# A change to a kernel

A Trainium2 kernel in Tile. Each change is traced through the code before it is run; then its result is given, and at the end why.

## The inputs

From the reference program:

~~~python
kernel_name = 'mk_conv_preact_d2_conv_nchw256_f8a961'
def setup_inputs(seed: int = 0):
    np.random.seed(seed)
    _w = jnp.asarray
    def _rec_inputs():
        import jax
        import jax.numpy as jnp
        _gk = jax.random.key(seed)
        x = -0.0002928 + 1 * jax.random.normal(jax.random.fold_in(_gk, 1), (4, 256, 64, 64), jnp.float32)
        return x
    x = _rec_inputs()
    def _L0_conv_setup():
        import jax, jax.numpy as jnp
        import numpy as np
        from jax import lax
        NUM_HEADS = 8
        HEAD_DIM = 32
        DIM = NUM_HEADS * HEAD_DIM
        SR = 2
        B, H, W = (4, 64, 64)
        key = jax.random.key(seed)
        ks = jax.random.split(key, 6)
        x = jax.random.normal(ks[0], (B, DIM, H, W), dtype=jnp.float32)
        Wq = jax.random.normal(ks[1], (DIM, DIM), dtype=jnp.float32) * (1.0 / np.sqrt(DIM))
        Wk = jax.random.normal(ks[2], (DIM, DIM, SR, SR), dtype=jnp.float32) * (1.0 / np.sqrt(DIM * SR * SR))
        Wv = jax.random.normal(ks[3], (DIM, DIM, SR, SR), dtype=jnp.float32) * (1.0 / np.sqrt(DIM * SR * SR))
        rel_h = jax.random.normal(ks[4], (1, NUM_HEADS, HEAD_DIM, 1, H // SR), dtype=jnp.float32)
        rel_w = jax.random.normal(ks[5], (1, NUM_HEADS, HEAD_DIM, W // SR, 1), dtype=jnp.float32)
        return {'x': x, 'Wq': Wq, 'Wk': Wk, 'Wv': Wv, 'rel_h': rel_h, 'rel_w': rel_w}
    _L0_conv_all = _L0_conv_setup()
    _L0_conv_in = {k: v for k, v in _L0_conv_all.items() if k in ('Wq', 'Wk', 'Wv', 'rel_h', 'rel_w', )}
    del _L0_conv_all
    def _L1_conv_setup():
        import jax, jax.numpy as jnp
        import numpy as np
        from jax import lax
        DIM = 256
        NUM_HEADS = 8
        AREA = 4
        HEAD_DIM = DIM // NUM_HEADS
        def _conv1x1(x, w, b):
            return jnp.einsum('bchw,oc->bohw', x, w) + b[None, :, None, None]
        def _dwconv7(x, w, b):
            y = lax.conv_general_dilated(x, w, window_strides=(1, 1), padding=[(3, 3), (3, 3)], dimension_numbers=('NCHW', 'OIHW', 'NCHW'), feature_group_count=x.shape[1])
            return y + b[None, :, None, None]
        key = jax.random.key(seed)
        ks = jax.random.split(key, 7)
        B, C, H, W = (4, DIM, 64, 64)
        x = jax.random.normal(ks[0], (B, C, H, W), dtype=jnp.float32)
        s = 0.02
        w_qkv = jax.random.normal(ks[1], (3 * C, C), dtype=jnp.float32) * s
        b_qkv = jnp.zeros((3 * C,), dtype=jnp.float32)
        w_pe = jax.random.normal(ks[2], (C, 1, 7, 7), dtype=jnp.float32) * s
        b_pe = jnp.zeros((C,), dtype=jnp.float32)
        w_proj = jax.random.normal(ks[3], (C, C), dtype=jnp.float32) * s
        b_proj = jnp.zeros((C,), dtype=jnp.float32)
        return {'x': x, 'w_qkv': w_qkv, 'b_qkv': b_qkv, 'w_pe': w_pe, 'b_pe': b_pe, 'w_proj': w_proj, 'b_proj': b_proj}
    _L1_conv_all = _L1_conv_setup()
    _L1_conv_in = {k: v for k, v in _L1_conv_all.items() if k in ('w_qkv', 'b_qkv', 'w_pe', 'b_pe', 'w_proj', 'b_proj', )}
    del _L1_conv_all
    return {
        "x": x,
        "L0_conv_Wq": _L0_conv_in["Wq"],
        "L0_conv_Wk": _L0_conv_in["Wk"],
        "L0_conv_Wv": _L0_conv_in["Wv"],
        "L0_conv_rel_h": _L0_conv_in["rel_h"],
        "L0_conv_rel_w": _L0_conv_in["rel_w"],
        "L1_conv_w_qkv": _L1_conv_in["w_qkv"],
        "L1_conv_b_qkv": _L1_conv_in["b_qkv"],
        "L1_conv_w_pe": _L1_conv_in["w_pe"],
        "L1_conv_b_pe": _L1_conv_in["b_pe"],
        "L1_conv_w_proj": _L1_conv_in["w_proj"],
        "L1_conv_b_proj": _L1_conv_in["b_proj"],
    }
~~~

## The kernel

This version passes the check below. Parts that the changes do not touch are left out, as marked.

~~~python
from contextlib import ExitStack
import concourse.bass as bass
import concourse.tile as tile
from concourse import mybir
# ... lines 5 to 10 stand in the diff
P = 128
B, C, HH, WW = 4, 256, 64, 64
N = HH * WW
CT = C // P
NH, HD = 8, 32
NAREA = 4
TA = N // NAREA
RA = HH // NAREA
# ... lines 19 to 35 stand in the diff
    wq0: bass.AP,
    wk0: bass.AP,
    wv0: bass.AP,
    relh: bass.AP,
    relw: bass.AP,
    wqkv: bass.AP,
    bqkv: bass.AP,
    wpe: bass.AP,
    bpe: bass.AP,
    wproj: bass.AP,
    bproj: bass.AP,
    out: bass.AP,
# ... lines 48 to 66 stand in the diff
    wqkv_sb = const.tile([P, CT, 3, C], FP, name="wqkv_sb")
    wp_sb = const.tile([P, CT, C], FP, name="wp_sb")
    S.dma_start(wk0_sb, wk0.rearrange("(t p) k o -> p t k o", p=P))
    S.dma_start(wv0_sb, wv0.rearrange("(t p) k o -> p t k o", p=P))
    S.dma_start(wq0_sb, wq0.rearrange("(t p) o -> p t o", p=P))
    relh_sb = const.tile([P, CT, 32], FP, name="relh_sb")
    relw_sb = const.tile([P, CT, 32], FP, name="relw_sb")
    S.dma_start(relh_sb, relh.rearrange("(t p) j -> p t j", p=P))
    S.dma_start(relw_sb, relw.rearrange("(t p) j -> p t j", p=P))
    G.dma_start(wqkv_sb, wqkv.rearrange("(t p) k o -> p t k o", p=P))
    G.dma_start(wp_sb, wproj.rearrange("(t p) o -> p t o", p=P))
    wpe_sb = const.tile([P, CT, 49], FP, name="wpe_sb")
    G.dma_start(wpe_sb, wpe.rearrange("(t p) k -> p t k", p=P))
    bqkv_sb = const.tile([P, 3, CT], FP, name="bqkv_sb")
    G.dma_start(bqkv_sb, bqkv.rearrange("k (t p) -> p k t", p=P))
    bpe_sb = const.tile([P, CT], FP, name="bpe_sb")
    G.dma_start(bpe_sb, bpe.rearrange("(t p) -> p t", p=P))
    bproj_sb = const.tile([P, CT], FP, name="bproj_sb")
    G.dma_start(bproj_sb, bproj.rearrange("(t p) -> p t", p=P))
    bv_row = const.tile([1, C], FP, name="bv_row")
# ... lines 87 to 89 left out
    gmat = const.tile([P, P // 8, 8], FP, name="gmat")
    G.memset(gmat, 0.125)
    G.affine_select(
        out=gmat, in_=gmat, compare_op=ALU.is_ge, fill=0.0, base=0,
        pattern=[[-8, P // 8], [0, 8]], channel_multiplier=1,
    )
    G.affine_select(
        out=gmat, in_=gmat, compare_op=ALU.is_ge, fill=0.0, base=7,
        pattern=[[8, P // 8], [0, 8]], channel_multiplier=-1,
    )
    gmat = gmat.rearrange("p g e -> p (g e)")
    neghalf = const.tile([P, CT], FP, name="neghalf")
# ... lines 102 to 104 left out
    def ps_small(name):
        return psum.tile([P, CH], FP, tag="m", name=name, bufs=1)
    def ps_wide(name):
        return psum.tile([P, 2, CH], FP, tag="s", name=name, bufs=3)
    def ps_any(name, wide):
        return ps_wide(name)[:, 0, :] if wide else ps_small(name)
    bv_bc = const.tile([P, C], FP, name="bv_bc")
    bv_ps = ps_small("bv_ps")
    T.matmul(bv_ps[:, :C], lhsT=ones_row, rhs=bv_row, start=True, stop=True)
    V.tensor_copy(bv_bc, bv_ps[:, :C])
    def stats_tile(name):
        return pool.tile([P, CT, 2 * NAREA, 6], FP, tag="st", name=name, bufs=2)
    def add_stats(st, xt, a, half):
        for t in range(CT):
            V.bn_stats(out=st[:, t, 2 * a + half, :], in_=xt[:, t, half * CH : (half + 1) * CH])
    def group_stats(st, name):
        mv = pool.tile([P, CT, 2], FP, tag="mv", name=f"mv_{name}", bufs=2)
# ... lines 122 to 125 left out
        mean = pool.tile([P, CT], FP, tag="gmean", name=f"gmean_{name}", bufs=2)
        V.tensor_copy(mean, mean_ps[:, :CT])
        dev = pool.tile([P, CT], FP, tag="dev", name=f"dev_{name}", bufs=2)
# ... lines 129 to 133 left out
        var = pool.tile([P, CT], FP, tag="gvar", name=f"gvar_{name}", bufs=2)
        V.tensor_scalar_add(var, var_ps[:, :CT], EPS)
        rstd = pool.tile([P, CT], FP, tag="rstd", name=f"rstd_{name}", bufs=2)
        G.tensor_tensor(rstd, var, neghalf, ALU.pow)
        return mean, rstd
    def normed(xtiles, mean, rstd, r0, r1, name):
        h = pool.tile([P, CT, RP * WW], FP, tag="h", name=f"h_{name}", bufs=2)
        for a in range(NAREA):
            lo, hi = max(r0, a * RA), min(r1, (a + 1) * RA)
            if lo < hi:
                for t in range(CT):
                    V.tensor_scalar(
                        h[:, t, (lo - r0) * WW : (hi - r0) * WW],
                        xtiles[a][:, t, (lo - a * RA) * WW : (hi - a * RA) * WW],
                        mean[:, t : t + 1], rstd[:, t : t + 1],
                        ALU.subtract, ALU.mult,
                    )
        return h
    def pair_tiles(tag, cols, bufs, name):
        return [pool.tile([P, cols], FP, tag=tag, name=f"{name}_{s}", bufs=bufs) for s in range(2)]
    def k_tiles(name):
        tiles = pair_tiles("k", MK, 6, name)
        for kt in tiles:
            G.memset(kt[32:33, :], 1.0)
            G.memset(kt[96:97, :], 1.0)
        return tiles
    def v_tile(name):
        v = pool.tile([P, NKT, NH // 2, 3, HD], FP, tag="v", name=name, bufs=2)
        for kt in range(NKT):
            G.memset(v[:, kt, :, 1, :], 1.0)
        return v
# ... lines 165 to 176 left out
    def project_heads(tiles, cols, w, h, hcols, bias, name, wide=False):
        ps = ps_any(name, wide)
# ... lines 179 to 181 left out
    def max_item(u, n):
        qt, half = n // 2, n % 2
# ... lines 184 to 196 left out
        V.tensor_reduce(u.nm, u.mx, AX.X, ALU.max, negate=True)
    def max_rows(u):
        ps = ps_small("nm_rows")
# ... lines 200 to 207 left out
    def probs(u, kt):
        s = ps_wide("s_exp")
        for i in range(2):
            rows = slice(64 * i, 64 * i + 33)
# ... lines 212 to 216 left out
        S.activation(p, s, AF.Exp, scale=SCALE)
        return p
    def weighted(u, av, kt, p):
        for i in range(2):
            T.matmul(
                av[64 * i : 64 * i + 64, :], lhsT=u.v[:, kt, 2 * u.qd + i, u.s : u.s + 2, :],
                rhs=p[:, i, :], start=(kt == 0), stop=(kt == NKT - 1),
            )
    def divide(u, av):
        rc = pool.tile([P, CH], FP, tag="rc", name="rc", bufs=2)
        for i in range(2):
            o = slice(64 * i + 32 * u.s, 64 * i + 32 * u.s + 32)
            d = slice(64 * i + 32 - 32 * u.s, 64 * i + 64 - 32 * u.s)
            V.reciprocal(rc[o, :], av[d, :])
# ... lines 231 to 237 stand in the diff
        open_unit(units[0])
        for n in range(8):
            max_item(units[0], n)
        max_join(units[0])
        max_rows(units[0])
        for ui, u in enumerate(units):
            nx = units[ui + 1] if ui + 1 < len(units) else None
            u.v, u.att = u.v_of(), u.att_of()
            av = psum.tile([P, CH], FP, tag="av", name="av", bufs=1)
            todo = side.get(ui, [])
            done = 0
            before = None
            for j in range(NKT):
# ... lines 251 to 260 left out
                if before is not None:
                    weighted(u, av, j - 1, before)
                before = p
                upto = (len(todo) * (j + 1)) // NKT
                for f in todo[done:upto]:
                    f()
                done = upto
            weighted(u, av, NKT - 1, before)
            divide(u, av)
# ... lines 270 to 284 stand in the diff
                for u in range(2):
                    V.tensor_scalar(
                        taps[:, t, u].rearrange("p w (i j) -> p w i j", j=32), pixels[:, t, u],
# ... lines 288 to 294 stand in the diff
                        ps, lhsT=wk0_sb[:, t, 2 * u + w, qd * P : (qd + 1) * P],
                        rhs=taps[:, t, u, w], start=(n == 0), stop=(n == 7),
                    )
                kp = pool.tile([P, CH], FP, tag="rc", name="kp", bufs=2)
                kp = kp[:, :256].rearrange("p (i j) -> p i j", j=32)
                V.tensor_add(kp, ps.rearrange("p (i j) -> p i j", j=32), relh_sb[:, qd : qd + 1, :].to_broadcast([P, 8, 32]))
                for i in range(4):
                    rows = slice(32 * i, 32 * i + 32)
                    dst = ks[qd][i % 2][64 * (i // 2) : 64 * (i // 2) + 32, a * 256 : (a + 1) * 256]
                    V.tensor_add(
                        dst.rearrange("p (i j) -> p i j", j=32), kp[rows],
# ... lines 306 to 312 stand in the diff
                        ps, lhsT=taps[:, t, u, w, m * P : (m + 1) * P],
# ... lines 314 to 333 stand in the diff
            xc = xs[a][:, :, half * CH : (half + 1) * CH]
            G.tensor_tensor(xc, xc, atts[c], ALU.add)
        def finish(c):
            add_stats(st1, xs[c // 2], c // 2, c % 2)
        ngroups = 16
        groups = [
            lambda g=g: (qs[g], ks[g % 2], lambda: v, lambda: att_of(g // 2)) for g in range(ngroups)
        ]
        side = {u: [] for u in range(2 * ngroups)}
        for a in range(1, NAREA):
            side[8 * a - 4].append(lambda a=a: make_h(a))
        for g in range(1, ngroups):
            side[2 * g - 2].append(lambda g=g: make_q(g))
        for c in range(7):
            side[4 * c + 4].append(lambda c=c: add_residual(c))
            side[4 * c + 5].append(lambda c=c: finish(c))
        make_h(0)
        make_q(0, True)
        attend(groups, side)
# ... lines 353 to 387 stand in the diff
                        ps[:, n * C : (n + 1) * C], lhsT=hs[a][:, t, own(a, (2 * m + n) * P, P)],
                        rhs=wqkv_sb[:, t, 2, :], start=(t == 0), stop=(t == CT - 1),
                    )
            for n in range(2):
                V.tensor_add(
                    vs[a][:, 2 * m + n, :, 0::2, :], by_head_pairs(ps[:, n * C : (n + 1) * C]),
                    by_head_pairs(bv_bc),
# ... lines 395 to 407 stand in the diff
                        rhs=hs[a][:, tt, (lo - r0) * WW : (hi - r0) * WW],
                        start=(tt == 0), stop=(tt == CT - 1),
                    )
                at = lo - (a * RA - HALO)
                S.activation(
                    pad[:, at : at + hi - lo, HALO : HALO + WW],
                    ps[:, :n].rearrange("p (r w) -> p r w", w=WW),
                    AF.Identity, bias=bqkv_sb[:, 2, t : t + 1],
                )
        def tap(a, n):
# ... lines 418 to 424 stand in the diff
            if n == 0:
                V.tensor_scalar(acc[0], src[0], w[0], bpe_sb[:, 0:1], ALU.mult, ALU.add)
                S.activation(acc[1], src[1], AF.Identity, bias=bpe_sb[:, 1:2], scale=w[1])
                return
            V.scalar_tensor_tensor(acc[0], src[0], w[0], acc[0], ALU.mult, ALU.add)
            tmp = pool.tile([P, TA], FP, tag="tmp", name="tmp", bufs=2)
            S.activation(tmp.rearrange("p (r w) -> p r w", w=WW), src[1], AF.Copy, scale=w[1])
# ... lines 432 to 447 stand in the diff
                        start=(t == 0), stop=(t == CT - 1),
                    )
# ... lines 450 to 456 stand in the diff
                qs[g], ks[g // 4, g % 2], lambda: vs[g // 4], lambda: att_of(g // 2)
            )
            for g in range(ngroups)
        ]
        side = {u: [] for u in range(2 * ngroups)}
        for a in range(NAREA):
            u0 = 8 * a
            if a > 0:
                side[u0 - 4].append(lambda a=a: make_h(a))
# ... lines 466 to 475 left out
        for a in range(NAREA):
            u0 = 8 * a
            for t in range(CT):
                side[u0 + 1].append(lambda a=a, t=t: make_pad(a, t))
            for n in range(49):
                side[u0 + 2 + n // 10].append(lambda a=a, n=n: tap(a, n))
        make_h(0)
        for half in range(2):
            make_k(0, 0, half, True)
        make_q(0, True)
# ... lines 486 to 498 stand in the diff
):
    import numpy as np
    import concourse.bacc as bacc
    from concourse.bass_utils import run_bass_kernel_spmd
    given = {
        "x": np.asarray(x).reshape(B, C, N),
        "wq0": np.asarray(L0_conv_Wq).T,
        "wk0": np.asarray(L0_conv_Wk).transpose(1, 2, 3, 0).reshape(C, 4, C),
        "wv0": np.asarray(L0_conv_Wv).transpose(1, 2, 3, 0).reshape(C, 4, C),
# ... lines 508 to 518 left out
    args = [
        nc.dram_tensor(f"in_{k}", v.shape, mybir.dt.from_np(v.dtype), kind="ExternalInput").ap()
        for k, v in given.items()
    ]
    args.append(nc.dram_tensor("out_0", (B, C, N), FP, kind="ExternalOutput").ap())
# ... lines 524 to 527 left out
~~~

## The check

Each version is built for the chip and then run in the instruction-level simulator with its race detector on. The run must end, and the outputs must be finite and agree with the reference within bounds. A version can fail by a data race, a semaphore race, a deadlock, NaN or inf, wrong values, a read of memory that it has not written, or a refusal by the build. The simulator fills memory that was never written with NaN and refuses most reads of bytes that still belong to an earlier tile. Tile gives a tile its slot at its first write; tiles of one tag take their slots in the order in which the code first writes them, while other ready work may be reordered; a deadlock over slots is found when the kernel is built.

## Change 1, to the kernel above

~~~diff
--- before.py
+++ after.py
@@ -5,6 +5,7 @@
 from concourse.masks import make_identity
 from concourse._compat import with_exitstack
 FP = mybir.dt.float32
+I32 = mybir.dt.int32
 AF = mybir.ActivationFunctionType
 ALU = mybir.AluOpType
 AX = mybir.AxisListType
@@ -19,17 +20,516 @@
 MK = 1024
 NKT = MK // P
 CH = 512
+NCH = N // CH
+RC = CH // WW
 HALO = 3
 PW = WW + 2 * HALO
 RP = RA + 2 * HALO
+NTAP = 49
 EPS = 1e-5
 SCALE = HD ** -0.5
 MAX_STEPS = [[0, 1], [2, 3], [4], [5], [6], [7], [], []]
-class Unit:
+LIMIT = 1e25
+BLOCKS = [("A", 0), ("A", 1), ("B", 0), ("A", 2), ("B", 1), ("A", 3), ("B", 2), ("B", 3)]
+UNITS = 2 * NCH
+@with_exitstack
+def direct_path(
+    ctx: ExitStack,
+    tc: tile.TileContext,
+    x: bass.AP,
+    wq0: bass.AP,
+    wk0: bass.AP,
+    wv0: bass.AP,
+    relh: bass.AP,
+    relw: bass.AP,
+    wqkv: bass.AP,
+    bqkv: bass.AP,
+    wpe: bass.AP,
+    bpe: bass.AP,
+    wproj: bass.AP,
+    bproj: bass.AP,
+    out: bass.AP,
+    bad: bass.AP,
+):
+    nc = tc.nc
+    V, S, G, T = nc.vector, nc.scalar, nc.gpsimd, nc.tensor
+    const = ctx.enter_context(tc.tile_pool(name="const", bufs=1))
+    pool = ctx.enter_context(tc.tile_pool(name="work", bufs=1))
+    psum = ctx.enter_context(tc.tile_pool(name="psum", bufs=1, space=bass.MemoryType.PSUM))
+    dram = ctx.enter_context(tc.tile_pool(name="dram", bufs=1, space=bass.MemoryType.DRAM))
+    xv = x.rearrange("b (t p) n -> b p t n", p=P)
+    ov = out.rearrange("b (t p) n -> b p t n", p=P)
+    xmid = [[dram.tile([P, CT, CH], FP, name=f"xmid_{b}_{c}") for c in range(NCH)] for b in range(B)]
+    conv = [[dram.tile([P, CT, CH], FP, name=f"conv_{b}_{c}") for c in range(NCH)] for b in range(B)]
+    def load_area(b, a):
+        xa = pool.tile([P, CT, TA], FP, tag="xa", name=f"xa_{b}_{a}", bufs=1)
+        nc.sync.dma_start(xa, xv[b][:, :, a * TA : (a + 1) * TA])
+        return xa
+    def chunk_tile(name):
+        return pool.tile([P, CT, CH], FP, tag="chunk", name=name, bufs=7)
+    def load_chunk(b, c, name):
+        xc = chunk_tile(f"{name}_{b}_{c}")
+        nc.sync.dma_start(xc, xv[b][:, :, c * CH : (c + 1) * CH])
+        return xc
+    first = [load_chunk(0, c, "xs") for c in range(4)]
+    wq0_sb = const.tile([P, CT, C], FP, name="wq0_sb")
+    wk0_sb = const.tile([P, CT, 4, C], FP, name="wk0_sb")
+    wv0_sb = const.tile([P, CT, 4, C], FP, name="wv0_sb")
+    wqkv_sb = const.tile([P, CT, 3, C], FP, name="wqkv_sb")
+    wp_sb = const.tile([P, CT, C], FP, name="wp_sb")
+    S.dma_start(wk0_sb, wk0.rearrange("(t p) k o -> p t k o", p=P))
+    S.dma_start(wv0_sb, wv0.rearrange("(t p) k o -> p t k o", p=P))
+    S.dma_start(wq0_sb, wq0.rearrange("(t p) o -> p t o", p=P))
+    relh_sb = const.tile([P, CT, 32], FP, name="relh_sb")
+    relw_sb = const.tile([P, CT, 32], FP, name="relw_sb")
+    S.dma_start(relh_sb, relh.rearrange("(t p) j -> p t j", p=P))
+    S.dma_start(relw_sb, relw.rearrange("(t p) j -> p t j", p=P))
+    G.dma_start(wqkv_sb, wqkv.rearrange("(t p) k o -> p t k o", p=P))
+    G.dma_start(wp_sb, wproj.rearrange("(t p) o -> p t o", p=P))
+    wpe_sb = const.tile([P, CT, NTAP], FP, name="wpe_sb")
+    G.dma_start(wpe_sb, wpe.rearrange("(t p) k -> p t k", p=P))
+    bqkv_sb = const.tile([P, 3, CT], FP, name="bqkv_sb")
+    G.dma_start(bqkv_sb, bqkv.rearrange("k (t p) -> p k t", p=P))
+    bpe_sb = const.tile([P, CT], FP, name="bpe_sb")
+    G.dma_start(bpe_sb, bpe.rearrange("(t p) -> p t", p=P))
+    bproj_sb = const.tile([P, CT], FP, name="bproj_sb")
+    G.dma_start(bproj_sb, bproj.rearrange("(t p) -> p t", p=P))
+    bv_row = const.tile([1, C], FP, name="bv_row")
+    G.dma_start(bv_row, bqkv[2:3, :])
+    gmat = const.tile([P, P // 8, 8], FP, name="gmat")
+    G.memset(gmat, 0.125)
+    G.affine_select(
+        out=gmat, in_=gmat, compare_op=ALU.is_ge, fill=0.0, base=0,
+        pattern=[[-8, P // 8], [0, 8]], channel_multiplier=1,
+    )
+    G.affine_select(
+        out=gmat, in_=gmat, compare_op=ALU.is_ge, fill=0.0, base=7,
+        pattern=[[8, P // 8], [0, 8]], channel_multiplier=-1,
+    )
+    gmat = gmat.rearrange("p g e -> p (g e)")
+    neghalf = const.tile([P, CT], FP, name="neghalf")
+    G.memset(neghalf, -0.5)
+    ones = const.tile([P, P], FP, name="ones")
+    G.memset(ones, 1.0)
+    sums = const.tile([P, 2, len(BLOCKS) * UNITS], FP, name="sums")
+    def ps_pair(name):
+        return psum.tile([P, 2, CH], FP, tag="s", name=name, bufs=3)
+    bv_bc = const.tile([P, C], FP, name="bv_bc")
+    bv_ps = ps_pair("bv_ps")
+    T.matmul(bv_ps[:, 0, :C], lhsT=ones[0:1, :], rhs=bv_row, start=True, stop=True)
+    V.tensor_copy(bv_bc, bv_ps[:, 0, :C])
+    plan = {}
+    def at(g, j, f):
+        g, j = g + int(j // NKT), int(j % NKT)
+        plan.setdefault((g, j), []).append(f)
+    stats, norms = {}, {}
+    def stats_of(key):
+        if key not in stats:
+            stats[key] = pool.tile([P, CT, NCH, 6], FP, tag="st", name=f"st_{key[0]}{key[1]}", bufs=3)
+        return stats[key]
+    def plan_norm(key, g, j):
+        name = f"{key[0]}{key[1]}"
+        mv = pool.tile([P, CT, 2], FP, tag="mv", name=f"mv_{name}", bufs=2)
+        mean = pool.tile([P, CT], FP, tag="gmean", name=f"gmean_{name}", bufs=3)
+        dev = pool.tile([P, CT], FP, tag="dev", name=f"dev_{name}", bufs=2)
+        var = pool.tile([P, CT], FP, tag="gvar", name=f"gvar_{name}", bufs=2)
+        rstd = pool.tile([P, CT], FP, tag="rstd", name=f"rstd_{name}", bufs=3)
+        norms[key] = (mean, rstd)
+        def aggregate():
+            for t in range(CT):
+                V.bn_aggr(out=mv[:, t, :], in_=stats[key][:, t].rearrange("p c s -> p (c s)"))
+        def means():
+            ps = ps_pair(f"gm_{name}")[:, 0, :CT]
+            T.matmul(ps, lhsT=gmat, rhs=mv[:, :, 0], start=True, stop=True)
+            V.tensor_copy(mean, ps)
+            V.tensor_sub(dev, mv[:, :, 0], mean)
+            V.tensor_mul(dev, dev, dev)
+            V.tensor_add(dev, dev, mv[:, :, 1])
+        def variances():
+            ps = ps_pair(f"gv_{name}")[:, 0, :CT]
+            T.matmul(ps, lhsT=gmat, rhs=dev, start=True, stop=True)
+            V.tensor_scalar_add(var, ps, EPS)
+            G.tensor_tensor(rstd, var, neghalf, ALU.pow)
+        at(g, j, aggregate)
+        at(g, j + 1, means)
+        at(g, j + 3, variances)
+    def normalize(key, dst, src, t):
+        mean, rstd = norms[key]
+        V.tensor_scalar(dst, src, mean[:, t : t + 1], rstd[:, t : t + 1], ALU.subtract, ALU.mult)
+    qs, ks, vs, atts = {}, {}, {}, {}
+    def k_tile(key):
+        ks[key] = pool.tile([P, MK], FP, tag="k", name="k_" + "_".join(map(str, key)), bufs=4)
+        return ks[key]
+    def v_tile(key):
+        vs[key] = pool.tile([P, NKT, C], FP, tag="v", name="v_" + "_".join(map(str, key)), bufs=2)
+        return vs[key]
+    def scores(unit, j):
+        q, k = unit[1](), unit[2]()
+        p = [pool.tile([P, 2, CH], FP, tag="p", name="p", bufs=5) for _ in range(2)]
+        pairs = [ps_pair("s"), ps_pair("s")]
+        for h in range(4):
+            rows = slice(HD * h, HD * h + HD)
+            T.matmul(
+                pairs[h // 2][:, h % 2, :], lhsT=k[rows, j * P : (j + 1) * P], rhs=q[rows, :],
+                start=True, stop=True,
+            )
+        for i in range(2):
+            S.activation(p[i], pairs[i], AF.Exp, scale=SCALE)
+        return p
+    def weighted(unit, j, p, sums_ps):
+        av, den = sums_ps
+        v = unit[3]()
+        for h in range(4):
+            T.matmul(
+                av[HD * h : HD * h + HD, :], lhsT=v[:, j, unit[0] * P + HD * h : unit[0] * P + HD * h + HD],
+                rhs=p[h // 2][:, h % 2, :], start=(j == 0), stop=(j == NKT - 1),
+            )
+        for h in range(4):
+            T.matmul(
+                den[HD * h : HD * h + HD, :], lhsT=ones[:, :HD],
+                rhs=p[h // 2][:, h % 2, :], start=(j == 0), stop=(j == NKT - 1),
+            )
+    def divide(g, unit, sums_ps):
+        av, den = sums_ps
+        av_sb = pool.tile([P, CH], FP, tag="av", name="av_sb", bufs=2)
+        den_sb = pool.tile([P, CH], FP, tag="den", name="den_sb", bufs=2)
+        rc = pool.tile([P, CH], FP, tag="rc", name="rc", bufs=1)
+        S.copy(av_sb, av)
+        S.activation(den_sb, den, AF.Copy, accum_out=sums[:, 0, g : g + 1])
+        V.reciprocal(rc, den_sb)
+        V.tensor_mul(unit[4]()[:, unit[0], :], av_sb, rc)
+        V.tensor_reduce(sums[:, 1, g : g + 1], rc, AX.X, ALU.add)
+    def att_of(key):
+        if key not in atts:
+            atts[key] = pool.tile([P, CT, CH], FP, tag="att", name="att_" + "_".join(map(str, key)), bufs=2)
+        return atts[key]
+    def plan_a(b, u, prep):
+        key = ("A", b)
+        areas = {}
+        seen = {}
+        def look(c):
+            seen[c] = first[c] if b == 0 and c < len(first) else load_chunk(b, c, "xs")
+        def add_stats(c):
+            for t in range(CT):
+                V.bn_stats(out=stats_of(key)[:, t, c, :], in_=seen[c][:, t, :])
+        taps = {}
+        def load(a):
+            areas[a] = load_area(b, a)
+        def make_taps(a):
+            h = pool.tile([P, CT, TA], FP, tag="h", name=f"taps_{b}_{a}", bufs=3)
+            taps[a] = h.rearrange("p t (u w n) -> p t u w n", u=2, w=2)
+            pixels = areas[a].rearrange("p t (i u j w) -> p t u w i j", u=2, w=2, j=32)
+            for t in range(CT):
+                for i in range(2):
+                    normalize(
+                        key, taps[a][:, t, i].rearrange("p w (i j) -> p w i j", j=32), pixels[:, t, i], t
+                    )
+        def make_k(a, qd):
+            if a == 0:
+                k_tile(("A", b, qd))
+            ps = ps_pair(f"k0ps_{b}_{a}_{qd}")[:, 0, :256]
+            for n in range(8):
+                t, i, w = n // 4, n // 2 % 2, n % 2
+                T.matmul(
+                    ps, lhsT=wk0_sb[:, t, 2 * i + w, qd * P : (qd + 1) * P],
+                    rhs=taps[a][:, t, i, w], start=(n == 0), stop=(n == 7),
+                )
+            kp = pool.tile([P, 8, 32], FP, tag="kp", name="kp", bufs=2)
+            V.tensor_add(
+                kp, ps.rearrange("p (i j) -> p i j", j=32), relh_sb[:, qd : qd + 1, :].to_broadcast([P, 8, 32])
+            )
+            V.tensor_add(
+                ks["A", b, qd][:, a * 256 : (a + 1) * 256].rearrange("p (i j) -> p i j", j=32), kp,
+                relw_sb[:, qd, 8 * a : 8 * a + 8].unsqueeze(2).to_broadcast([P, 8, 32]),
+            )
+        def make_v(a, m):
+            if a == 0 and m == 0:
+                v_tile(key)
+            ps = ps_pair(f"v0ps_{b}_{a}_{m}")[:, 0, :C]
+            for n in range(8):
+                t, i, w = n // 4, n // 2 % 2, n % 2
+                T.matmul(
+                    ps, lhsT=taps[a][:, t, i, w, m * P : (m + 1) * P],
+                    rhs=wv0_sb[:, t, 2 * i + w, :], start=(n == 0), stop=(n == 7),
+                )
+            S.copy(vs[key][:, 2 * a + m, :], ps)
+        for c in range(NCH):
+            at(prep + c // 2, 4 * (c % 2), lambda c=c: look(c))
+            at(prep + c // 2, 4 * (c % 2) + 3, lambda c=c: add_stats(c))
+        plan_norm(key, prep + 4, 1)
+        for a in range(NAREA):
+            g = prep + 5 + 2 * a
+            at(g - 1, 4, lambda a=a: load(a))
+            at(g, 2, lambda a=a: make_taps(a))
+            for qd in range(2):
+                at(g + 1, 1 + 4 * qd, lambda a=a, qd=qd: make_k(a, qd))
+            for m in range(2):
+                at(g + 2, 1 + 4 * m, lambda a=a, m=m: make_v(a, m))
+        xcs, hqs = {}, {}
+        def fetch(c):
+            xcs[c] = load_chunk(b, c, "xc")
+        def norm_chunk(c):
+            hqs[c] = chunk_tile(f"hq_{b}_{c}")
+            for t in range(CT):
+                normalize(key, hqs[c][:, t, :], xcs[c][:, t, :], t)
+        def make_q(c):
+            qs["A", b, c] = pool.tile([P, 2, CH], FP, tag="q", name=f"q0_{b}_{c}", bufs=2)
+            ps = ps_pair(f"q0ps_{b}_{c}")
+            for qd in range(2):
+                for t in range(CT):
+                    T.matmul(
+                        ps[:, qd, :], lhsT=wq0_sb[:, t, qd * P : (qd + 1) * P], rhs=hqs[c][:, t, :],
+                        start=(t == 0), stop=(t == CT - 1),
+                    )
+            S.copy(qs["A", b, c], ps)
+        def add_residual(c):
+            G.tensor_tensor(xcs[c], xcs[c], atts["A", b, c], ALU.add)
+        def store_chunk(c):
+            for t in range(CT):
+                V.bn_stats(out=stats_of(("B", b))[:, t, c, :], in_=xcs[c][:, t, :])
+            nc.sync.dma_start(xmid[b][c], xcs[c])
+        for c in range(NCH):
+            g = u + 2 * c
+            at(g - 2, 4, lambda c=c: fetch(c))
+            at(g - 1, 1, lambda c=c: norm_chunk(c))
+            at(g - 1, 4, lambda c=c: make_q(c))
+            at(g + 2, 3, lambda c=c: add_residual(c))
+            at(g + 2, 5, lambda c=c: store_chunk(c))
+        return [
+            (
+                n % 2,
+                lambda n=n: qs["A", b, n // 2][:, n % 2, :],
+                lambda n=n: ks["A", b, n % 2],
+                lambda: vs[key],
+                lambda n=n: att_of(("A", b, n // 2)),
+            )
+            for n in range(UNITS)
+        ]
+    def plan_b(b, u):
+        key = ("B", b)
+        hs = {}
+        def load(a):
+            hs[a] = pool.tile([P, CT, TA], FP, tag="h", name=f"h1_{b}_{a}", bufs=3)
+            for half in range(2):
+                nc.sync.dma_start(hs[a][:, :, half * CH : (half + 1) * CH], xmid[b][2 * a + half])
+        def norm(a):
+            for t in range(CT):
+                normalize(key, hs[a][:, t, :], hs[a][:, t, :], t)
+        def make_k(a, qd):
+            k = k_tile(("B", b, a, qd))
+            ps = ps_pair(f"k1ps_{b}_{a}_{qd}")
+            for half in range(2):
+                for t in range(CT):
+                    T.matmul(
+                        ps[:, half, :], lhsT=wqkv_sb[:, t, 1, qd * P : (qd + 1) * P],
+                        rhs=hs[a][:, t, half * CH : (half + 1) * CH], start=(t == 0), stop=(t == CT - 1),
+                    )
+            S.activation(
+                k.rearrange("p (h n) -> p h n", h=2), ps, AF.Identity, bias=bqkv_sb[:, 1, qd : qd + 1]
+            )
+        def make_v(a, half):
+            if half == 0:
+                v_tile(("B", b, a))
+            ps = ps_pair(f"v1ps_{b}_{a}_{half}").rearrange("p k (m c) -> p (k m) c", m=2)
+            for m in range(4):
+                kt = 4 * half + m
+                for t in range(CT):
+                    T.matmul(
+                        ps[:, m, :], lhsT=hs[a][:, t, kt * P : (kt + 1) * P],
+                        rhs=wqkv_sb[:, t, 2, :], start=(t == 0), stop=(t == CT - 1),
+                    )
+            V.tensor_add(
+                vs["B", b, a][:, 4 * half : 4 * half + 4, :], ps, bv_bc.unsqueeze(1).to_broadcast([P, 4, C])
+            )
+        def make_q(c):
+            qs["B", b, c] = pool.tile([P, 2, CH], FP, tag="q", name=f"q1_{b}_{c}", bufs=2)
+            ps = ps_pair(f"q1ps_{b}_{c}")
+            for qd in range(2):
+                for t in range(CT):
+                    T.matmul(
+                        ps[:, qd, :], lhsT=wqkv_sb[:, t, 0, qd * P : (qd + 1) * P],
+                        rhs=hs[c // 2][:, t, (c % 2) * CH : (c % 2 + 1) * CH],
+                        start=(t == 0), stop=(t == CT - 1),
+                    )
+            for qd in range(2):
+                S.activation(
+                    qs["B", b, c][:, qd, :], ps[:, qd, :], AF.Identity, bias=bqkv_sb[:, 0, qd : qd + 1]
+                )
+        for a in range(NAREA):
+            g = u + 4 * a
+            at(g - 6, 3, lambda a=a: load(a))
+            at(g - 5, 2, lambda a=a: norm(a))
+            for qd in range(2):
+                at(g - 4, 1 + 4 * qd, lambda a=a, qd=qd: make_k(a, qd))
+            for half in range(2):
+                at(g - 2 - half, 1, lambda a=a, half=half: make_v(a, 1 - half))
+        for c in range(NCH):
+            at(u + 2 * c - 1, 4, lambda c=c: make_q(c))
+        rest = {}
+        def load_rest(c):
+            cv = chunk_tile(f"cv_{b}_{c}")
+            xm = chunk_tile(f"xm_{b}_{c}")
+            nc.sync.dma_start(cv, conv[b][c])
+            nc.sync.dma_start(xm, xmid[b][c])
+            rest[c] = cv, xm
+        def add_conv(c):
+            G.tensor_tensor(rest[c][0], rest[c][0], atts["B", b, c], ALU.add)
+        def project(c):
+            cv, xm = rest[c]
+            ps = ps_pair(f"ops_{b}_{c}")
+            for to in range(CT):
+                for t in range(CT):
+                    T.matmul(
+                        ps[:, to, :], lhsT=wp_sb[:, t, to * P : (to + 1) * P], rhs=cv[:, t, :],
+                        start=(t == 0), stop=(t == CT - 1),
+                    )
+            for to in range(CT):
+                V.scalar_tensor_tensor(
+                    xm[:, to, :], ps[:, to, :], bproj_sb[:, to : to + 1], xm[:, to, :], ALU.add, ALU.add
+                )
+            nc.sync.dma_start(ov[b][:, :, c * CH : (c + 1) * CH], xm)
+        for c in range(NCH):
+            g = u + 2 * c
+            at(g + 2, 1, lambda c=c: load_rest(c))
+            at(g + 2, 3, lambda c=c: add_conv(c))
+            at(g + 3, 2, lambda c=c: project(c))
+        return [
+            (
+                n % 2,
+                lambda n=n: qs["B", b, n // 2][:, n % 2, :],
+                lambda n=n: ks["B", b, n // 4, n % 2],
+                lambda n=n: vs["B", b, n // 4],
+                lambda n=n: att_of(("B", b, n // 2)),
+            )
+            for n in range(UNITS)
+        ]
+    halos = {}
+    def plan_conv(b, a, start, pace):
+        key = ("B", b)
+        r0 = 0 if a == 0 else a * RA + HALO
+        r1 = min(HH, (a + 1) * RA + HALO)
+        top = a * RA - HALO
+        hc = []
+        def load():
+            hc.append(pool.tile([P, CT, (RA + HALO) * WW], FP, tag="hc", name=f"hc_{b}_{a}", bufs=1))
+            for c in range(r0 // RC, (r1 - 1) // RC + 1):
+                lo, hi = max(r0, c * RC), min(r1, (c + 1) * RC)
+                nc.sync.dma_start(
+                    hc[0][:, :, (lo - r0) * WW : (hi - r0) * WW],
+                    xmid[b][c][:, :, (lo - c * RC) * WW : (hi - c * RC) * WW],
+                )
+        def norm():
+            for t in range(CT):
+                part = hc[0][:, t, : (r1 - r0) * WW]
+                normalize(key, part, part, t)
+        def plan_tile(t, start):
+            made = {}
+            def clear():
+                made["pad"] = pool.tile([P, RP, PW], FP, tag="pad", name=f"pad_{b}_{a}_{t}", bufs=2)
+                G.memset(made["pad"], 0.0)
+                if a > 0:
+                    G.tensor_copy(made["pad"][:, : 2 * HALO, HALO : HALO + WW], halos[t])
+            def fill(lo, hi, last):
+                ps = ps_pair(f"pad_ps_{b}_{a}_{t}_{lo}")
+                n = 0
+                for at_ in range(lo, hi, RC):
+                    rows = min(RC, hi - at_)
+                    for tt in range(CT):
+                        T.matmul(
+                            ps[:, n, : rows * WW], lhsT=wqkv_sb[:, tt, 2, t * P : (t + 1) * P],
+                            rhs=hc[0][:, tt, (at_ - r0) * WW : (at_ - r0 + rows) * WW],
+                            start=(tt == 0), stop=(tt == CT - 1),
+                        )
+                    n += 1
+                S.activation(
+                    made["pad"][:, lo - top : hi - top, HALO : HALO + WW],
+                    ps.rearrange("p k (r w) -> p (k r) w", w=WW)[:, : hi - lo, :],
+                    AF.Identity, bias=bqkv_sb[:, 2, t : t + 1],
+                )
+                if last and a < NAREA - 1:
+                    halos[t] = pool.tile([P, 2 * HALO, WW], FP, tag=f"halo{t}", name=f"halo_{b}_{a}_{t}", bufs=1)
+                    G.tensor_copy(halos[t], made["pad"][:, RA:, HALO : HALO + WW])
+            def tap(n):
+                dy, dx = n // 7, n % 7
+                src = made["pad"][:, dy : dy + RA, dx : dx + WW]
+                w = wpe_sb[:, t, n : n + 1]
+                if n == 0:
+                    made["acc"] = pool.tile([P, TA], FP, tag="acc", name=f"acc_{b}_{a}_{t}", bufs=2)
+                    made["rows"] = made["acc"].rearrange("p (r w) -> p r w", w=WW)
+                    V.tensor_scalar(made["rows"], src, w, bpe_sb[:, t : t + 1], ALU.mult, ALU.add)
+                else:
+                    V.scalar_tensor_tensor(made["rows"], src, w, made["rows"], ALU.mult, ALU.add)
+            def store():
+                for half in range(2):
+                    nc.sync.dma_start(
+                        conv[b][2 * a + half][:, t, :], made["acc"][:, half * CH : (half + 1) * CH]
+                    )
+            when = lambda units: ((start + units) * NKT) // 1
+            at(0, when(-1.0), clear)
+            parts = [(lo, min(lo + 2 * RC, r1)) for lo in range(r0, r1, 2 * RC)]
+            for n, (lo, hi) in enumerate(parts):
+                at(0, when(-0.7 + 0.3 * n), lambda lo=lo, hi=hi: fill(lo, hi, hi == r1))
+            for n in range(NTAP):
+                at(0, when(pace * n / NTAP), lambda n=n: tap(n))
+            at(0, when(pace), store)
+        at(0, ((start - 1.6) * NKT) // 1, load)
+        at(0, ((start - 1.2) * NKT) // 1, norm)
+        for t in range(CT):
+            plan_tile(t, start + t * pace)
+    units = []
+    ends = {}
+    for i, (layer, b) in enumerate(BLOCKS):
+        u = i * UNITS
+        if layer == "A":
+            units += plan_a(b, u, u - UNITS)
+            ends[b] = u + UNITS
+            plan_norm(("B", b), u + UNITS, 6)
+        else:
+            units += plan_b(b, u)
+    pace = 3.3
+    start = 0.0
+    for b in range(B):
+        start = max(start, ends[b] + 3.0)
+        for a in range(NAREA):
+            plan_conv(b, a, start, pace)
+            start += CT * pace
+    def do(g, j):
+        for f in plan.pop((g, j), []):
+            f()
+    for g, j in sorted(k for k in plan if k[0] < 0):
+        do(g, j)
+    before = None
+    for g, unit in enumerate(units):
+        for j in range(NKT):
+            p = scores(unit, j)
+            if j > 0:
+                do(g, j)
+            if before is not None:
+                weighted(*before)
+                if j == 0:
+                    divide(g - 1, units[g - 1], before[3])
+                    do(g, j)
+            elif j == 0:
+                do(g, j)
+            if j == 0:
+                both = [psum.tile([P, CH], FP, tag=name, name=name, bufs=1) for name in ("av", "den")]
+            before = (unit, j, p, both)
+    weighted(*before)
+    divide(len(units) - 1, units[-1], before[3])
+    for g, j in sorted(plan):
+        do(g, j)
+    within = pool.tile([P, 2 * len(units)], FP, tag="within", name="within", bufs=1)
+    V.tensor_scalar(within, sums.rearrange("p k g -> p (k g)"), LIMIT, None, ALU.is_le)
+    least = pool.tile([P, 1], FP, tag="least", name="least", bufs=1)
+    V.tensor_reduce(least, within, AX.X, ALU.min)
+    ps = ps_pair("count")[0:1, 0, 0:1]
+    T.matmul(ps, lhsT=least, rhs=ones[:, 0:1], start=True, stop=True)
+    V.tensor_scalar(bad, ps, -1.0, float(P), ALU.mult, ALU.add)
+class PairUnit:
     def __init__(self, group, qd, s):
         self.group, self.qd, self.s = group, qd, s
 @with_exitstack
-def two_attention_layers(
+def general_path(
     ctx: ExitStack,
     tc: tile.TileContext,
     x: bass.AP,
@@ -48,19 +548,18 @@
 ):
     nc = tc.nc
     V, S, G, T = nc.vector, nc.scalar, nc.gpsimd, nc.tensor
-    const = ctx.enter_context(tc.tile_pool(name="const", bufs=1))
-    pool = ctx.enter_context(tc.tile_pool(name="work", bufs=1))
-    psum = ctx.enter_context(tc.tile_pool(name="psum", bufs=1, space=bass.MemoryType.PSUM))
+    const = ctx.enter_context(tc.tile_pool(name="gconst", bufs=1))
+    pool = ctx.enter_context(tc.tile_pool(name="gwork", bufs=1))
+    psum = ctx.enter_context(tc.tile_pool(name="gpsum", bufs=1, space=bass.MemoryType.PSUM))
     xv = x.rearrange("b (t p) n -> b p t n", p=P)
     ov = out.rearrange("b (t p) n -> b p t n", p=P)
     def load_x(b):
         tiles = []
         for a in range(NAREA):
-            xt = pool.tile([P, CT, TA], FP, tag="x", name=f"x_{b}_{a}", bufs=5)
-            nc.sync.dma_start(xt, xv[b][:, :, a * TA : (a + 1) * TA])
+            xt = pool.tile([P, CT, TA], FP, tag="x", name=f"x_{a}", bufs=5)
+            nc.sync.dma_start(xt, xv[bass.ds(b, 1)].rearrange("o p t n -> p (o t) n")[:, :, a * TA : (a + 1) * TA])
             tiles.append(xt)
         return tiles
-    xs = load_x(0)
     wq0_sb = const.tile([P, CT, C], FP, name="wq0_sb")
     wk0_sb = const.tile([P, CT, 4, C], FP, name="wk0_sb")
     wv0_sb = const.tile([P, CT, 4, C], FP, name="wv0_sb")
@@ -231,7 +730,7 @@
             row = 32 * (u.s + 2 * i)
             V.tensor_mul(u.att[row : row + 32, u.qd, :], av[o, :], rc[o, :])
     def attend(groups, side):
-        units = [Unit(g, g % 2, s) for g in range(len(groups)) for s in range(2)]
+        units = [PairUnit(g, g % 2, s) for g in range(len(groups)) for s in range(2)]
         def open_unit(u):
             q, k, u.v_of, u.att_of = groups[u.group]()
             u.q, u.k = q[u.s], k[u.s]
@@ -270,15 +769,15 @@
     def att_tile(name):
         return pool.tile([P, CT, CH], FP, tag="att", name=name, bufs=3)
     def layer0(b, xs):
-        st = stats_tile(f"st0_{b}")
+        st = stats_tile(f"st0")
         for a in range(NAREA):
             for half in range(2):
                 add_stats(st, xs[a], a, half)
-        mean, rstd = group_stats(st, f"0_{b}")
-        ks = [k_tiles(f"k0_{b}_{qd}") for qd in range(2)]
-        v = v_tile(f"v0_{b}")
+        mean, rstd = group_stats(st, f"0")
+        ks = [k_tiles(f"k0_{qd}") for qd in range(2)]
+        v = v_tile(f"v0")
         for a in range(NAREA):
-            h = pool.tile([P, CT, RP * WW], FP, tag="h", name=f"h_0kv_{b}_{a}", bufs=2)
+            h = pool.tile([P, CT, RP * WW], FP, tag="h", name=f"h_0kv_{a}", bufs=2)
             taps = h[:, :, :TA].rearrange("p t (u w n) -> p t u w n", u=2, w=2)
             pixels = xs[a].rearrange("p t (i u j w) -> p t u w i j", u=2, w=2, j=32)
             for t in range(CT):
@@ -288,7 +787,7 @@
                         mean[:, t : t + 1], rstd[:, t : t + 1], ALU.subtract, ALU.mult,
                     )
             for qd in range(2):
-                ps = ps_any(f"k0ps_{b}_{a}_{qd}", True)[:, :256]
+                ps = ps_any(f"k0ps_{a}_{qd}", True)[:, :256]
                 for n in range(8):
                     t, u, w = n // 4, n // 2 % 2, n % 2
                     T.matmul(
@@ -306,7 +805,7 @@
                         relw_sb[rows, qd, 8 * a : 8 * a + 8].unsqueeze(2).to_broadcast([32, 8, 32]),
                     )
             for m in range(2):
-                ps = ps_any(f"v0ps_{b}_{a}_{m}", True)[:, :C]
+                ps = ps_any(f"v0ps_{a}_{m}", True)[:, :C]
                 for n in range(8):
                     t, u, w = n // 4, n // 2 % 2, n % 2
                     T.matmul(
@@ -314,20 +813,20 @@
                         rhs=wv0_sb[:, t, 2 * u + w, :], start=(n == 0), stop=(n == 7),
                     )
                 S.copy(v[:, 2 * a + m, :, 0::2, :], by_head_pairs(ps))
-        st1 = stats_tile(f"st1_{b}")
+        st1 = stats_tile(f"st1")
         hs, qs, atts = {}, {}, {}
         def make_h(a):
-            hs[a] = normed(xs, mean, rstd, a * RA, (a + 1) * RA, f"0_{b}_{a}")
+            hs[a] = normed(xs, mean, rstd, a * RA, (a + 1) * RA, f"0_{a}")
         def make_q(g, wide=False):
             c, qd = g // 2, g % 2
-            qs[g] = pair_tiles("q", CH, 4, f"q0_{b}_{g}")
+            qs[g] = pair_tiles("q", CH, 4, f"q0_{g}")
             project_heads(
                 qs[g], slice(0, CH), wq0_sb[:, :, qd * P : (qd + 1) * P], hs[c // 2],
-                slice((c % 2) * CH, (c % 2 + 1) * CH), None, f"q0ps_{b}_{g}", wide,
+                slice((c % 2) * CH, (c % 2 + 1) * CH), None, f"q0ps_{g}", wide,
             )
         def att_of(c):
             if c not in atts:
-                atts[c] = att_tile(f"att0_{b}_{c}")
+                atts[c] = att_tile(f"att0_{c}")
             return atts[c]
         def add_residual(c):
             a, half = c // 2, c % 2
@@ -353,35 +852,35 @@
         add_residual(7)
         finish(7)
         return st1
-    def layer1(b, xs, st, next_x):
-        mean, rstd = group_stats(st, f"1_{b}")
+    def layer1(b, xs, st):
+        mean, rstd = group_stats(st, f"1")
         hs, qs, ks, vs, atts, pads, accs = {}, {}, {}, {}, {}, {}, {}
         def rows_of(a):
             return max(0, a * RA - HALO), min(HH, (a + 1) * RA + HALO)
         def make_h(a):
-            hs[a] = normed(xs, mean, rstd, *rows_of(a), f"1_{b}_{a}")
+            hs[a] = normed(xs, mean, rstd, *rows_of(a), f"1_{a}")
         def own(a, c0, n):
             off = (a * RA - rows_of(a)[0]) * WW + c0
             return slice(off, off + n)
         def make_q(g, wide=False):
             a, half, qd = g // 4, g // 2 % 2, g % 2
-            qs[g] = pair_tiles("q", CH, 4, f"q1_{b}_{g}")
+            qs[g] = pair_tiles("q", CH, 4, f"q1_{g}")
             project_heads(
                 qs[g], slice(0, CH), wqkv_sb[:, :, 0, qd * P : (qd + 1) * P], hs[a],
-                own(a, half * CH, CH), bqkv_sb[:, 0, qd : qd + 1], f"q1ps_{b}_{g}", wide,
+                own(a, half * CH, CH), bqkv_sb[:, 0, qd : qd + 1], f"q1ps_{g}", wide,
             )
         def make_k(a, qd, half, wide=False):
             if half == 0:
-                ks[a, qd] = k_tiles(f"k1_{b}_{a}_{qd}")
+                ks[a, qd] = k_tiles(f"k1_{a}_{qd}")
             project_heads(
                 ks[a, qd], slice(half * CH, (half + 1) * CH), wqkv_sb[:, :, 1, qd * P : (qd + 1) * P],
                 hs[a], own(a, half * CH, CH), bqkv_sb[:, 1, qd : qd + 1],
-                f"k1ps_{b}_{a}_{qd}_{half}", wide,
+                f"k1ps_{a}_{qd}_{half}", wide,
             )
         def make_v(a, m, wide=False):
             if m == 0:
-                vs[a] = v_tile(f"v1_{b}_{a}")
-            ps = ps_any(f"v1ps_{b}_{a}_{m}", wide)
+                vs[a] = v_tile(f"v1_{a}")
+            ps = ps_any(f"v1ps_{a}_{m}", wide)
             for n in range(2):
                 for t in range(CT):
                     T.matmul(
@@ -395,13 +894,13 @@
                 )
         def make_pad(a, t):
             r0, r1 = rows_of(a)
-            pad = pool.tile([P, RP, PW], FP, tag=f"pad{t}", name=f"pad_{b}_{a}_{t}", bufs=1)
+            pad = pool.tile([P, RP, PW], FP, tag=f"pad{t}", name=f"pad_{a}_{t}", bufs=1)
             pads[a, t] = pad
             G.memset(pad, 0.0)
             for lo in range(r0, r1, 8):
                 hi = min(lo + 8, r1)
                 n = (hi - lo) * WW
-                ps = ps_small(f"pad_ps_{b}_{a}_{t}_{lo}")
+                ps = ps_small(f"pad_ps_{a}_{t}_{lo}")
                 for tt in range(CT):
                     T.matmul(
                         ps[:, :n], lhsT=wqkv_sb[:, tt, 2, t * P : (t + 1) * P],
@@ -418,7 +917,7 @@
             dy, dx = n // 7, n % 7
             if n == 0:
                 for t in range(CT):
-                    accs[a, t] = pool.tile([P, TA], FP, tag=f"acc{t}", name=f"acc_{b}_{a}_{t}", bufs=1)
+                    accs[a, t] = pool.tile([P, TA], FP, tag=f"acc{t}", name=f"acc_{a}_{t}", bufs=1)
             src = [pads[a, t][:, dy : dy + RA, dx : dx + WW] for t in range(CT)]
             acc = [accs[a, t].rearrange("p (r w) -> p r w", w=WW) for t in range(CT)]
             w = [wpe_sb[:, t, n : n + 1] for t in range(CT)]
@@ -432,16 +931,16 @@
             G.tensor_tensor(accs[a, 1], accs[a, 1], tmp, ALU.add)
         def att_of(c):
             if c not in atts:
-                atts[c] = att_tile(f"att1_{b}_{c}")
+                atts[c] = att_tile(f"att1_{c}")
             return atts[c]
         def finish(a, half):
             cols = slice(half * CH, (half + 1) * CH)
             for t in range(CT):
                 acc = accs[a, t][:, cols]
                 G.tensor_tensor(acc, acc, atts[2 * a + half][:, t, :], ALU.add)
-            o = att_tile(f"o_{b}_{a}_{half}")
+            o = att_tile(f"o_{a}_{half}")
             for to in range(CT):
-                ps = ps_small(f"ops_{b}_{a}_{half}_{to}")
+                ps = ps_small(f"ops_{a}_{half}_{to}")
                 for t in range(CT):
                     T.matmul(
                         ps, lhsT=wp_sb[:, t, to * P : (to + 1) * P], rhs=accs[a, t][:, cols],
@@ -450,7 +949,9 @@
                 V.scalar_tensor_tensor(
                     o[:, to, :], ps, bproj_sb[:, to : to + 1], xs[a][:, to, cols], ALU.add, ALU.add
                 )
-            nc.sync.dma_start(ov[b][:, :, a * TA + half * CH : a * TA + (half + 1) * CH], o)
+            nc.sync.dma_start(
+                ov[bass.ds(b, 1)].rearrange("o p t n -> p (o t) n")[:, :, a * TA + half * CH : a * TA + (half + 1) * CH], o
+            )
         ngroups = 16
         groups = [
             lambda g=g: (
@@ -486,13 +987,21 @@
         for m in range(4):
             make_v(0, m, True)
         attend(groups, side)
-        nxt = next_x()
         for half in range(2):
             finish(NAREA - 1, half)
-        return nxt
-    for b in range(B):
-        st1 = layer0(b, xs)
-        xs = layer1(b, xs, st1, lambda: load_x(b + 1) if b + 1 < B else None)
+    with tc.For_i(0, B, 1) as b:
+        xs = load_x(b)
+        layer1(b, xs, layer0(b, xs))
+def two_attention_layers(tc: tile.TileContext, *args: bass.AP):
+    nc = tc.nc
+    with tc.tile_pool(name="verdict", bufs=1) as pool:
+        bad = pool.tile([1, 1], I32, name="bad")
+        direct_path(tc, *args, bad)
+        count = nc.values_load(
+            bad, min_val=0, max_val=P, skip_runtime_bounds_check_because="a count of partitions"
+        )
+        with tc.If(count > 0):
+            general_path(tc, *args)
 def kernel(
     x, L0_conv_Wq, L0_conv_Wk, L0_conv_Wv, L0_conv_rel_h, L0_conv_rel_w,
     L1_conv_w_qkv, L1_conv_b_qkv, L1_conv_w_pe, L1_conv_b_pe, L1_conv_w_proj, L1_conv_b_proj,
~~~

### Trace

1. The diff, in order.
- Adds `I32`, `NCH` = 8, `RC` = 8, `NTAP` = 49, `LIMIT`, `BLOCKS` (8 blocks) and `UNITS` = 16.
- Adds `direct_path`. New SBUF tags of `work`, beside the small stats tags: `xa`, `chunk` (7), `st`, `k` (4), `v` (2), `p` (5), `av`, `den`, `rc`, `att` (2), `h` (3), `kp`, `q` (2), `hc`, `pad` (2), `halo{t}`, `acc` (2), `within`, `least`. PSUM tags: `s` (3 × 2 banks), `av`, `den`. DRAM tiles: `xmid`, `conv`. Work is placed by `at(g, j, f)`.
- `Unit` becomes `PairUnit`; the old kernel becomes `general_path` with renamed pools and tiles.
- `load_x` and the output store use `bass.ds(b, 1)`; the batch loop becomes `tc.For_i`; the prefetch goes.
- The new top function reads `bad` with `values_load` and runs `general_path` under `tc.If(count > 0)`.

2. Order of tracing. `plan_a` and `plan_b` fill `plan`. The callbacks run later through `do(g, j)`, in ascending (g, j). Any callback that reads a dictionary entry needs the callback that creates the entry to come earlier in that order.

3. `plan_a` for b = 0, with u = 0 and prep = −16.
- `look(c)` runs at (−16 + c//2, 0 or 4) and `add_stats(c)` three steps later.
- `aggregate` is at (−12, 1), after the last `add_stats` at (−13, 7). `variances` is at (−12, 4).
- For a = 0, g = −11: `load` (−12, 4), `make_taps` (−11, 2), `make_k` (−10, 1) and (−10, 5), `make_v` (−9, 1) for m = 0 and (−9, 5) for m = 1.
- `if a == 0 and m == 0: v_tile(key)` therefore runs first.
- For a = 3, g = −5, and `make_v` ends at (−3, 5), before unit 0.
- `fetch(0)` is at (−2, 4), `norm_chunk(0)` at (−1, 1), `make_q(0)` at (−1, 4).
- `add_residual(c)` at (u + 2c + 2, 3) reads `atts["A", b, c]`. `divide` creates that entry for unit 2c at g = 2c + 1 and completes it for unit 2c + 1 at g = 2c + 2, j = 0. Both come before j = 3.

4. Block positions. u = 16·i gives A0 0, A1 16, B0 32, A2 48, B1 64, A3 80, B2 96, B3 112. `plan_norm(("B", 0), 16, 6)` follows `store_chunk(7)` at (16, 5). `norms[("B", b)]` is set at planning time.

5. `plan_b` for b = 0, with u = 32 and a = 0, so g = 32. `load` is at (26, 3), `norm` at (27, 2), `make_k` at (28, 1) and (28, 5). The `xmid[0]` stores ended at (16, 5), so the loads come after their writers.

6. Does `make_v` of `plan_b` create its tile before it uses it? The schedule line is `at(g - 2 - half, 1, lambda a=a, half=half: make_v(a, 1 - half))`.
- half = 0 places `make_v(0, 1)` at (30, 1).
- half = 1 places `make_v(0, 0)` at (29, 1).
- (29, 1) runs first with argument 0, and `if half == 0: v_tile(("B", b, a))` creates the entry. This suspicion closes.
- `hs[a]` was normalised at (27, 2). PSUM groups of 256 columns run one after another; a later `start` clears bits only, and the earlier group is already complete.

7. PSUM space. Tag `s` takes 3 × 2 = 6 banks and `av` and `den` one each, 8 in all. The pools of `direct_path` close before `general_path` opens its own 8.

8. SBUF space of `direct_path`, in bytes per partition.
- const: wq0 2048, wk0 8192, wv0 8192, wqkv 6144, wp 2048, relh and relw 512, wpe 416, biases 96, bv_row 1024, gmat 512, neghalf 32, ones 512, sums 1024, bv_bc 1024. Total 31776.
- work: xa 8192, chunk 28672, st 1152, the small stats tags 384, k 16384, v 16384, p 20480, av 4096, den 4096, rc 2048, att 8192, h 24576, kp 2048, q 8192, hc 9728, pad 2 × 6176 = 12352, halos 3072, acc 8192, within 1024, least 32. Total 179296.
- With `bad` the sum is 211104. The Trainium skill, SBUF — State Buffer, gives about 208 KiB usable, which is 212992. It fits by about 1,700 bytes.

9. Row tiles in `scores`. The four matmuls use K = 32 rows from partitions 0, 32, 64 and 96. Each writes `pairs[h // 2][:, h % 2, :]`, a bank of its own, so no two row tiles share a bank. In `weighted`, the four heads write different quadrants of `av`, which are column tiles, and each `start` clears only its own quadrant. The final `count` matmul has K = 128.

10. Slots of `k` (4). A0 holds 2 until unit 15, and A1 writes 2 from (6, 1). B0 a = 0 writes at (28, 1) into A0's freed slots. During B0, A2's pair arrives at g = 38. At that point area 1 (units 36–39, written at 32) is live and area 2 was written at (36, 1) and (36, 5), once area 0 ended at unit 35. So areas 1 and 2 hold all four slots at g = 38.

11. Follow that. A2 has u = 48 and prep = 32. For a = 0, g = 37, so `make_k(0, 0)` runs at (38, 1) and calls `k_tile(("A", 2, 0))`. It needs a fifth slot.
- `ks["B",0,1,0]` is last read by unit 38 (n = 6) at j = 7, and `ks["B",0,1,1]` by unit 39.
- The matmuls and `kp` add of `make_k` do not need the slot. Only the final `V.tensor_add` into `ks` waits, and unit 38's scores do not depend on it. The scheduler may delay that add until unit 38 ends.
- qd = 1 at (38, 5) waits for unit 39 in the same way.

12. The next writers. A2's pair now holds two slots until unit 63, and B0 area 2 holds two until units 42 and 43. Area 3's `make_k` at (40, 1) writes `k` from a `ps_pair` and needs a slot that frees only after unit 42's scores.
- Its PSUM tile holds one `s` slot meanwhile, and qd = 1 at (40, 5) holds a second until unit 43.
- `scores` takes two `s` tiles per step. With one slot left, pair 0 is written and read by Exp, it is released, and pair 1 follows, so progress continues.
- A third stuck tile would stop it.

13. Is there a third? Slots of `v` (2): B0 area 1 is written at (33, 1) and lives to unit 39. Area 2, written at (37, 1), follows area 0. A2's `make_v(0, 0)` at (39, 1) waits for unit 39 to end, holding an `s` tile, and then keeps that `v` slot to unit 63.
- Area 3's `make_v(3, 0)` at (41, 1) needs area 2's slot, which frees after unit 43's `weighted`.
- Its PSUM tile is first written in code order, before the `s` tiles of unit 41, j = 2.
- At that moment the tiles from (40, 1), (40, 5) and (41, 1) hold all three `s` slots. They are released only after units 42 and 43, whose scores need `s` slots.
- This is a cycle.

14. Remaining places. The `plan_conv` halos cover rows 13–18 for a = 1, matching r0 = 19 and top = 13. `sums` is fully written over 128 units. The lines that would decide how `values_load`, the `I32` write and `For_i` inside `If` are handled are not printed.

15. Forecast. No race or unwritten read was found, and space fits. The slot cycle at unit 41 among `k`, `v` and `s` follows from first-write order and holds on every schedule. The build should report a deadlock.

Verdict before the run: it deadlocks (chance of passing: 12 in 100).

### Result

The version deadlocked.

~~~text
DeadlockException: Deadlock detected!
Tile hc_1_0_8747 (needed by I-8748, InstDMACopy from kernel.py::417) is waiting for a slot of tag 'hc' of pool 'work' (bufs=1); all of that tag's slots are held by hc_0_3_7312.
Tile pad_1_0_1_9517 (needed by I-9518, InstMemset from kernel.py::429) is waiting for a slot of tag 'pad' of pool 'work' (bufs=2); all of that tag's slots are held by pad_0_3_1_8149, pad_1_0_0_8879.
Tile xa_2_3_8480 (needed by I-8481, InstDMACopy from kernel.py::66) is waiting for a slot of tag 'xa' of pool 'work' (bufs=1); all of that tag's slots are held by xa_2_2_8030.
Tile taps_2_2_8213 (needed by I-8214, InstTensorScalarPtr from kernel.py::158) is waiting for a slot of tag 'h' of pool 'work' (bufs=3); all of that tag's slots are held by h1_0_2_6748, h1_0_3_7581, taps_2_1_7774.
Tile k_B_0_3_0_7946 (needed by I-7952, InstActivation from kernel.py::327) is waiting for a slot of tag 'k' of pool 'work' (bufs=4); all of that tag's slots are held by k_A_2_0_7528, k_A_2_1_7627, k_B_0_2_0_7097, k_B_0_2_1_7202.
Tile v0ps_2_1_0_8175 (needed by I-8176, InstMatmult from kernel.py::251) is waiting for a slot of tag 's' of pool 'psum' (bufs=3); all of that tag's slots are held by k1ps_0_3_0_7947, k1ps_0_3_1_8053, v1ps_0_3_0_8165.
Tile v_B_0_3_8164 (needed by I-8174, InstTensorTensor from kernel.py::341) is waiting for a slot of tag 'v' of pool 'work' (bufs=2); all of that tag's slots are held by v_A_2_7733, v_B_0_2_7300.
If the tiles on a line above must be live at the same time, raise bufs= for their tag or give some of them another tag.
  line 1033, in kernel: with tile.TileContext(nc) as tc:
~~~

## Trying a fix

Step 13 found this fault. `k1ps_0_3_0`, `k1ps_0_3_1` and `v1ps_0_3_0` hold all 3 `s` slots; their results wait for slots of `k` (4) and `v` (2), held by A2 and B0 area 2. A2's early preparation must move behind area 2, since six `k` and three `v` slots exceed the about 1,700 spare bytes.

~~~diff
--- before.py
+++ after.py
@@ -259,11 +259,11 @@
         plan_norm(key, prep + 4, 1)
         for a in range(NAREA):
-            g = prep + 5 + 2 * a
-            at(g - 1, 4, lambda a=a: load(a))
-            at(g, 2, lambda a=a: make_taps(a))
+            g = prep + 11 + a
+            at(g, 2, lambda a=a: load(a))
+            at(g, 6, lambda a=a: make_taps(a))
             for qd in range(2):
-                at(g + 1, 1 + 4 * qd, lambda a=a, qd=qd: make_k(a, qd))
+                at(g + 1, 1 + 2 * qd, lambda a=a, qd=qd: make_k(a, qd))
             for m in range(2):
-                at(g + 2, 1 + 4 * m, lambda a=a, m=m: make_v(a, m))
+                at(g + 1, 5 + 2 * m, lambda a=a, m=m: make_v(a, m))
         xcs, hqs = {}, {}
         def fetch(c):
~~~

A2 now first writes `k` at (44, 1) and `v` at (44, 5), after B0 area 2 ends with unit 43, so 4 and 2 slots suffice; A3 follows likewise behind B1. `h` peaks at three tiles at (44, 6), and the last `make_v`, at (47, 7), precedes unit 48's weighted sums. Buffer counts and space stay as they were. The remaining risk is a fault hidden so far: the unprinted handling of `values_load`, `If` and `For_i`. Chance of passing: 77 in 100.

The patched version passed the check.

The run confirms that moving this preparation later removes the deadlock; the patched version was not run on a chip. It cures the fault, giving up the spread of an A block's K and V work over earlier units: it now falls in the last units before the block. "must move behind area 2" is too strong: slots taken from other tags could also make room. The one hunk also changes the steps within a unit; nothing tested those apart.

## Why change 1 failed

The rule: slots go in first-write order per tag, as the check says, and a holder keeps its slot until its last use. A PSUM tile whose evacuation waits for an SBUF slot is such a holder. Before the change, `layer0` wrote all its K and V before its own `attend`, and the batches were written in turn, so in code order no later block's K or V was first written during a running block.

On a chip. The build stops while the instructions are being ordered, so no program exists and nothing reaches a chip.

The trace in hindsight. Steps 12 and 13 decided it. Step 11 holds: the delayed adds into `ks` run once units 38 and 39 have been scored, before the next `kp` tile at (40, 1), and the message names no wait on `kp`. Step 8's "the small stats tags 384" holds: 2 + 3 + 2 + 2 + 3 = 12 slots of 32 bytes. Its fit by about 1,700 bytes rested on an approximate limit; the patched version keeps every buffer count and passes, so the buffers fit. Step 14 left `values_load` and `For_i` inside `If` open; the patched version keeps both and builds.

To carry over. When preparation for a later block is scheduled early inside a running block, count the live tiles of each tag at every first write. Then check whether evacuations waiting on a full SBUF tag hold all the PSUM slots that the releasing readers need.
